# A change to a kernel

A Trainium2 kernel in raw Bass. Each change is traced through the code before it is run; then its result is given, and at the end why.

## The inputs

From the reference program:

~~~python
kernel_name = 'mk_early_fusion_d2_tok_img256_r4_e532ba'
~~~

The reference program's inputs, by name, type and shape:

~~~text
x: float32 [4, 64, 128, 64]
txt: float32 [4, 77, 64]
L0_tok_W: float32 [64, 1152]
L0_attn_Wq: float32 [64, 64]
L0_attn_bq: float32 [64]
L0_attn_Wk: float32 [64, 64]
L0_attn_bk: float32 [64]
L0_attn_Wv: float32 [64, 64]
L0_attn_bv: float32 [64]
L0_attn_Wg: float32 [64, 192]
L0_attn_bg: float32 [192]
L0_attn_input_bias: float32 [64]
L0_attn_norm_scale: float32 [64]
L0_ffn_Wr: float32 [64, 8]
L0_ffn_br: float32 [8]
L0_ffn_W1: float32 [8, 64, 64]
L0_ffn_b1: float32 [8, 64]
L0_ffn_g1: float32 [8, 64]
L0_ffn_be1: float32 [8, 64]
L0_ffn_m1: float32 [8, 64]
L0_ffn_v1: float32 [8, 64]
L0_ffn_W2: float32 [8, 64, 64]
L0_ffn_b2: float32 [8, 64]
L0_ffn_g2: float32 [8, 64]
L0_ffn_be2: float32 [8, 64]
L0_ffn_m2: float32 [8, 64]
L0_ffn_v2: float32 [8, 64]
L0_ffn_Wo: float32 [8, 64, 64]
L0_ffn_bo: float32 [8, 64]
L1_attn_W_in: float32 [256, 64]
L1_attn_conv_w: float32 [128, 4]
L1_attn_conv_b: float32 [128]
L1_attn_W_xproj: float32 [80, 128]
L1_attn_W_dt: float32 [128, 16]
L1_attn_b_dt: float32 [128]
L1_attn_A_log: float32 [128, 32]
L1_attn_D: float32 [128]
L1_attn_W_out: float32 [64, 128]
L1_attn_W_ff1: float32 [32, 64]
L1_attn_b_ff1: float32 [32]
L1_attn_W_ff2: float32 [64, 32]
L1_attn_b_ff2: float32 [64]
L1_ffn_attention_mask: float32 [8, 1, 1, 1024]
L1_ffn_wr: float32 [64, 1]
L1_ffn_br: float32 [1]
L1_ffn_w1: float32 [64, 256]
L1_ffn_b1: float32 [256]
L1_ffn_w2: float32 [256, 64]
L1_ffn_b2: float32 [64]
~~~

## The kernel

This version passes the check below. Parts that the changes do not touch are left out, as marked.

~~~python
import math
from contextlib import ExitStack
import numpy as np
import concourse.bass as bass
from concourse import mybir
F32 = mybir.dt.float32
BF16 = mybir.dt.bfloat16
ALU = mybir.AluOpType
ACT = mybir.ActivationFunctionType
AX_X = mybir.AxisListType.X
B, C, T, V = 4, 64, 128, 64
D = 64
PATCH, STRIDE, PAD = 16, 8, 8
NP_ = (T + PAD - PATCH) // STRIDE + 1
NF = PATCH // 2 + 1
assert PATCH == 2 * STRIDE and T == NP_ * STRIDE
RH = STRIDE // 2
TXT = 77
TOK = V * NP_
S = TOK + TXT
NPAIR = B // 2
L = 16
NC = -(-S // L)
SP = NC * L
NG = 3
G = SP // NG
CG = NC // NG
HC = 64 // L
E = 8
DI, DS, DTR, KC = 128, 32, 16, 4
NSEG = B * NG
NRING = 4
DB = 32
NQ = DB // (128 // DS)
NSTEP = DI // (128 // DS) // 2
NJ = DI // DB
HM = 32
HF = 256
KEEP = max(1, int(0.5 * S)) - 1
NT = -(-S // 128)
LAST = S - 128 * (NT - 1)
LASTP = SP - 128 * (NT - 1)
RMS_SCALE = 2.0 ** -30
EDGE = 2.0 ** -7
SQS = 3.0 ** -0.5
assert G <= 512 and NC % NG == 0 and SP == NG * G
OG = 7
NOG = -(-D // OG)
WEIGHTS = [("Wq", 128), ("Wk", 128), ("Wv", 128), ("Wi", 128), ("Wf", 128), ("Wo", 128), ("Wr", E), ("ebias", 128),
# ... lines 50 to 53 left out
EXPERTS = [("E1", E * 128), ("E2", E * 128), ("E3", E * 128)]
COLS = ["bq", "bk", "bv", "bi", "bf", "bo", "ib", "ns", "br", "conv_b", "b_dt", "Dm", "ff1b", "ff2b", "b1a", "b1b", "b_dt_low"]
BN = ["b1", "b2", "g1", "g2", "be1", "be2", "m1", "m2", "v1", "v2"]
def places(sizes):
    at, out = 0, {}
    for name, n in sizes:
        out[name] = (at, n)
        at += n
    return out, at
def build(nc, x, txt, wdft, wts, wexp, bn, out, dbg=None):
    lay, nw = places(WEIGHTS)
    elay, ne = places(EXPERTS)
    with ExitStack() as ctx:
        def sb(name, shape, dt=F32):
            return ctx.enter_context(nc.sbuf_tensor(name, shape, dt))
        sems = {}
        def s(name):
            if name not in sems:
                sems[name] = ctx.enter_context(nc.semaphore(name))
            return sems[name]
        PS = ctx.enter_context(nc.psum_tensor("PS", [128, 8, 512], F32))
        W_ = sb("weights", [128, nw])
        def w(name):
            a, n = lay[name]
            return W_[:, a:a + n]
        def col(name):
            a = lay["cols"][0] + COLS.index(name)
            return W_[:, a:a + 1]
        H = sb("hidden", [128, NPAIR, SP])
# ... lines 83 to 100 left out
        dram_decay = nc.dram_tensor("decay_rows", [NPAIR, 2, D * NC], F32, kind="Internal").ap()
# ... lines 102 to 108 left out
        WV = [P4, P8]
        ve, dfw, hr = P1, P5, P6
        DBC = big[:, 0:NPAIR * D * NC].rearrange("p (a n) -> p a n", a=NPAIR)
        UM = big[:, NPAIR * D * NC:].rearrange("p (a n) -> p a n", a=NPAIR)
# ... lines 113 to 120 left out
        INTER_BANKS = (4, 5, 0, 1, 2, 3)
        CB = 512 // (2 * L)
        IB = -(-(NC - 1) // CB)
        NL = NPAIR * L
        EW = big[:, 0:ne]
        def ew(name, e):
            a = elay[name][0] + e * 128
            return EW[:, a:a + 128]
        def twin(a, i):
            return a.rearrange("p a t -> p (a t)")[:, i * NPAIR * G:(i + 1) * NPAIR * G].rearrange("p (a t) -> p a t", a=NPAIR)
# ... lines 131 to 141 left out
        def batch_array(i, b):
            return big[:, (4 * i + b) * SP:(4 * i + b + 1) * SP]
        assert 16 * SP <= 2 * NPAIR * D * NC
        B4, C4 = (pool_[:, a:a + 2].rearrange("p s a t -> p (s a t)") for a in (1, 3))
        def b4(seg):
            return B4[:, (seg % B) * SP + (seg // B) * G:(seg % B) * SP + (seg // B + 1) * G]
        def c4(seg):
            return C4[:, (seg % B) * SP + (seg // B) * G:(seg % B) * SP + (seg // B + 1) * G]
# ... lines 150 to 156 left out
        def high(a):
            return a.bitcast(BF16).rearrange("p (t two) -> p t two", two=2)[:, :, 1]
# ... lines 159 to 161 left out
        def soft(i, k):
            a = (i * 2 + k % 2 if i < 2 else 2 + i) * B * G
            return work[:, a:a + B * G].rearrange("p (b t) -> p b t", b=B)
        def pair_of(i, p):
            return big[:, (4 * i + 2 * p) * SP:(4 * i + 2 * p + 2) * SP].rearrange("q (b t) -> q b t", b=2)
        def ring(i):
            n = 2 * NRING * G
            return [work[:, i * n:(i + 1) * n].rearrange("p (c h t) -> p c h t", c=NRING, h=2)[:, c] for c in range(NRING)]
        hbuf, hcbuf, bx = ring(0), ring(1), ring(2)
        carry = sb("scan_carry", [128, B * DS])
        STACKED = 16 * 2 * 3 * NJ
        def at(i, seg):
            a = (4 * i + seg % B) * SP + (seg // B) * G
            return big[:, a:a + G]
        def at_k(i, k):
            return big[:, 4 * i * SP:4 * (i + 1) * SP].rearrange("p (b t) -> p b t", b=B)[:, :, k * G:(k + 1) * G]
        TOK_BANKS = ((0, 1, 2), (3, 6, 7), (4, 5, 6), (7, 0, 1))
        wrow = [(P5, P6)[b // 2][:, b % 2] for b in range(B)]
        hid = [P7, P8, P9, P10]
        RES = big[:, 0:B * NT * D].rearrange("p (b j d) -> p b j d", b=B, j=NT)
        beats = [big[:, 4096 + i * 640:4096 + i * 640 + SP // 2].bitcast(BF16) for i in range(3)]
        later = Wt[:, 0:SP]
        ROWS = [(128, [(b, 4 * i + j) for j in range(4)]) for b in range(B) for i in range(2)] + \
               [(LAST, [(b, NT - 1) for b in range(B)])]
        RANK_BANKS = (3, 6)
        RESID = [(p, j, nj, n) for p in range(NPAIR) for j, nj, n in ((0, 4, 128), (4, 4, 128), (NT - 1, 1, LAST))]
        groups = [(p, k) for p in range(NPAIR) for k in range(NG)]
        NGR = len(groups)
        def cols(k):
            return slice(k * G, (k + 1) * G)
        def half(b):
            return slice(64 * (b % 2), 64 * (b % 2) + 64)
        def block_pieces(b, h):
            b0, b1, b2 = TOK_BANKS[b]
            return [(b0, 1, 0, 7), (b1, 0, 7, 8), (b2, 0, 15, 1)] if h else [(b0, 0, 0, 8), (b1, 0, 8, 8)]
        def chunks(a):
            return a.rearrange("p (c r) -> p c r", r=L)
        def stepper(eng, name):
            n = [0]
            def step(ins):
                n[0] += 1
                ins.then_inc(s(name), 1)
                eng.wait_ge(s(name), n[0])
            return step
        def seq_of(e):
            return e * 128, min(128, SP - e * 128)
        def ln_mean(pe, n, g):
            p, k = groups[g]
            if g >= 2:
                pe.wait_ge(s("ln_centred"), NGR * (n - 1) + g - 1)
            nc.tensor.matmul(PS[:, g % 2, 0:G], w("ones"), H[:, p, cols(k)], start=True, stop=True).then_inc(s("ln_mean"), 1)
        def ln_var(pe, n, g, sq):
            p, k = groups[g]
            pe.wait_ge(s("ln_sq"), NGR * (n - 1) + g + 1)
            if g >= 2:
                pe.wait_ge(s("ln_ln"), NGR * (n - 1) + g - 1)
            nc.tensor.matmul(PS[:, 2 + g % 2, 0:G], w("ones"), sq[:, p, cols(k)], start=True, stop=True).then_inc(s("ln_var"), 1)
        def ln_square(act, n, g, xc, sq):
            p, k = groups[g]
            act.wait_ge(s("ln_centred"), NGR * (n - 1) + g + 1)
            nc.scalar.activation(sq[:, p, cols(k)], xc[:, p, cols(k)], ACT.Square).then_inc(s("ln_sq"), 1)
        def ln_log(act, n, g, rs):
            p, k = groups[g]
            act.wait_ge(s("ln_var"), NGR * (n - 1) + g + 1)
            nc.scalar.activation(rs[:, p, cols(k)], PS[:, 2 + g % 2, 0:G], ACT.Ln, bias=EPS5, scale=1.0 / D).then_inc(s("ln_ln"), 1)
        def ln_root(act, n, gs, rs):
            act.wait_ge(s("ln_ln"), NGR * (n - 1) + gs[-1] + 1)
            for g in gs:
                p, k = groups[g]
                nc.scalar.activation(rs[:, p, cols(k)], rs[:, p, cols(k)], ACT.Exp, scale=-0.5).then_inc(s("ln_rs"), 1)
        def ln_centre(dve, n, g, xc):
            p, k = groups[g]
            dve.wait_ge(s("ln_mean"), NGR * (n - 1) + g + 1)
            nc.vector.scalar_tensor_tensor(xc[:, p, cols(k)], PS[:, g % 2, 0:G], -1.0 / D, H[:, p, cols(k)],
                                           ALU.mult, ALU.add).then_inc(s("ln_centred"), 1)
        def ln_scale(dve, n, g, xc, rs):
            p, k = groups[g]
            dve.wait_ge(s("ln_rs"), NGR * (n - 1) + g + 1)
            nc.vector.tensor_tensor(xc[:, p, cols(k)], xc[:, p, cols(k)], rs[:, p, cols(k)], ALU.mult).then_inc(s("ln_out"), 1)
        def ln_pe(pe, n, ready, sq):
            for g in range(NGR + 1):
                if g < NGR:
                    ready(g)
                    ln_mean(pe, n, g)
                if g >= 1:
                    ln_var(pe, n, g - 1, sq)
        def ln_act(act, n, xc, sq, rs):
            for g in range(NGR + 1):
                if g < NGR:
                    ln_square(act, n, g, xc, sq)
                if g >= 1:
                    ln_log(act, n, g - 1, rs)
            ln_root(act, n, range(NGR), rs)
        def ln_dve(dve, n, xc, rs):
            for g in range(NGR):
                ln_centre(dve, n, g, xc)
            for g in range(NGR):
                ln_scale(dve, n, g, xc, rs)
        block = ctx.enter_context(nc.Block())
        @block.sync
        def _(sp):
# ... lines 263 to 284 left out
            for seg in range(NSEG):
                sp.wait_ge(s("rest_ready"), seg + 1)
                if seg == 1:
                    sp.wait_ge(s("xc_ps"), NPAIR * NG)
                    sp.wait_ge(s("z_ps"), NPAIR * NG)
                    sp.wait_ge(s("dt_ps"), NPAIR * NG)
                if seg >= 2:
                    sp.wait_ge(s("x_spread"), NSTEP * (seg - 1))
# ... lines 293 to 308 left out
        def _(pe):
# ... lines 310 to 315 left out
            def tokens_pe(b):
                pe.wait_ge(s(f"x_in{b}"), 32)
                for i, (m0, nm) in enumerate(((0, 8), (8, 8), (NP_, 1))):
                    if nm == 1:
                        pe.wait_ge(s("x_pad"), b + 1)
                    for q in range(RH):
                        last = nc.tensor.matmul(PS[:, TOK_BANKS[b][i], 0:nm * V], Wtok[:, q].rearrange("p h o -> p (h o)"),
                                                xs[:, b, m0:m0 + nm, q, :], start=(q == 0), stop=(q == RH - 1))
                last.then_inc(s("tok_ps"), 1)
# ... lines 325 to 382 left out
            def turn(u):
                p, (t0, n) = u // NT, seq_of(u % NT)
                if u >= 2:
                    pe.wait_ge(s("rows_ev"), u - 1)
                nc.tensor.transpose(PS[0:n, 6 + u % 2, 0:128], ve[:, p, t0:t0 + n], w("ident"))
                nc.tensor.transpose(PS[0:n, 6 + u % 2, 128:256], k_[:, p, t0:t0 + n], w("ident")).then_inc(s("rows_ps"), 1)
            def chunks_of(x_):
                i = x_ % IB
                return range(1 + i * CB, min(1 + (i + 1) * CB, NC))
# ... lines 392 to 435 left out
            def ready2(g):
                pe.wait_ge(s("mlstm_out"), g + 1)
# ... lines 438 to 451 left out
            NX = NG * E
            def layer1(n):
                if n >= 1:
                    pe.wait_ge(s("h1_ev"), n)
                for p in range(NPAIR):
                    last = nc.tensor.matmul(PS[:, 2 + p, 0:G], ew("E1", n % E), P1[:, p, cols(n // E)],
                                            start=True, stop=True)
                last.then_inc(s("l1_ps"), 1)
            def layer2(n):
                pe.wait_ge(s("h1_ev"), n + 1)
                if n >= 1:
                    pe.wait_ge(s("h2_ev"), n)
                for p in range(NPAIR):
                    last = nc.tensor.matmul(PS[:, 4 + p, 0:G], ew("E2", n % E), twin(h1b, n % 2)[:, p, :],
                                            start=True, stop=True)
                last.then_inc(s("l2_ps"), 1)
            def spread_weight(n):
                if n >= 2:
                    pe.wait_ge(s("hw_ready"), n - 1)
                nc.tensor.matmul(PS[:, 6 + n % 2, 0:G], pick8[:, (n % E) * 128:(n % E + 1) * 128], wTb[:, cols(n // E)],
                                 start=True, stop=True).then_inc(s("spread_w"), 1)
            def layer3(n):
                k, e = n // E, n % E
                pe.wait_ge(s("hw_ready"), n + 1)
                if e == 0 and k >= 1:
                    pe.wait_ge(s("ffn_out"), k)
                for p in range(NPAIR):
                    last = nc.tensor.matmul(PS[:, p, 0:G], ew("E3", e), twin(hwb, n % 2)[:, p, :],
                                            start=(e == 0), stop=False)
                    if e == E - 1:
                        pe.wait_ge(s("bias_weights"), 1)
                        last = nc.tensor.matmul(PS[:, p, 0:G], w("ebias"), wT[:, cols(k)], start=False, stop=True)
                last.then_inc(s("l3_ps"), 1)
# ... lines 485 to 494 left out
            def ready3(g):
                pe.wait_ge(s("ffn_out"), g % NG + 1)
                if g == 0:
                    pe.wait_ge(s("ffn_out"), NG)
# ... lines 499 to 520 left out
            def u_of(u, b2):
                return batch_array(0, 2 * (u % NPAIR) + b2)[:, cols(u // NPAIR)]
# ... lines 523 to 536 left out
            def steps_of(u):
                bank = 4 * (u % 2)
                pe.wait_ge(s("dlo_ev"), u + 1)
                for b2 in range(2):
                    last = nc.tensor.matmul(PS[:, bank + b2, 0:G], w("WdtT"), dlo[u % 2][:, b2, :], start=True, stop=True)
                last.then_inc(s("dt_ps"), 1)
                pe.wait_ge(s("b_ev"), u + 1)
                for b2 in range(2):
                    last = nc.tensor.matmul(PS[:, bank + 2 + b2, 0:G], w("XC"), u_of(u, b2), start=True, stop=True)
                last.then_inc(s("c_ps"), 1)
# ... lines 547 to 558 left out
            def spread_input(t):
                seg, i = t // NSTEP, t % NSTEP
                if i == 0:
                    pe.wait_ge(s(f"stack_in{seg % 2}"), STACKED * (seg // 2 + 1))
                if t:
                    pe.wait_ge(s("b_used"), t)
                for h in range(2):
                    last = nc.tensor.matmul(PS[:, 2 + h, 0:G], pick[:, (i // 2) * 128:(i // 2 + 1) * 128],
                                            high(stack[seg % 2][1][0:3 * DB, 2 * (i % 2) + h]), start=True, stop=True)
                last.then_inc(s("x_spread"), 1)
            def spread_step(t):
                seg, i = t // NSTEP, t % NSTEP
                if t >= 2:
                    pe.wait_ge(s("scanned"), 2 * (t - 1))
                for h in range(2):
                    last = nc.tensor.matmul(PS[:, 4 + 2 * (t % 2) + h, 0:G], pick[:, (i // 2) * 128:(i // 2 + 1) * 128],
                                            high(stack[seg % 2][0][0:3 * DB, 2 * (i % 2) + h]), start=True, stop=True)
                last.then_inc(s("dt_spread"), 1)
            def start_y(seg):
                if seg >= 2:
                    pe.wait_ge(s("ys_ready"), seg - 1)
                nc.tensor.matmul(PS[:, seg % 2, 0:G], diagD[:, :], at(0, seg), start=True, stop=False,
                                 skip_group_check=True)
            def add_y(t):
                seg, i = t // NSTEP, t % NSTEP
                if i == 0:
                    start_y(seg)
                pe.wait_ge(s("hc_ready"), t + 1)
                for h in range(2):
                    r = DB * (2 * (i % 2) + h)
                    last = nc.tensor.matmul(PS[r:r + DB, seg % 2, 0:G], w("ysel")[:, (i // 2) * DB:(i // 2 + 1) * DB],
                                            hcbuf[t % NRING][:, h, :], start=False, stop=(i == NSTEP - 1 and h == 1),
                                            skip_group_check=True)
                last.then_inc(s("y_added"), 1)
# ... lines 593 to 624 left out
            def ready4(g):
                pe.wait_ge(s("mamba_out"), g + 1)
            ln_pe(pe, 4, ready4, P2)
            pe.wait_ge(s("ln_out"), 4 * NGR)
            def weight_rows(b):
                for k in range(NG):
                    m = b * NG + k
                    if m >= 2:
                        pe.wait_ge(s("wrow_ev"), m - 1)
                    nc.tensor.matmul(PS[:, m % 2, 0:G], w("wr")[:, (b % 2) * 128:(b % 2 + 1) * 128], P1[:, b // 2, cols(k)],
                                     start=True, stop=True).then_inc(s("wrow_ps"), 1)
            def weight_columns(b):
                pe.wait_ge(s("wrow_ev"), NG * (b + 1))
                if b:
                    pe.wait_ge(s("wcol_ev"), b)
                for j in range(NT):
                    t0, n = j * 128, (128 if j < NT - 1 else LAST)
                    last = nc.tensor.transpose(PS[0:n, 2, b * NT + j:b * NT + j + 1], wrow[b][0:1, t0:t0 + n],
                                               w("ident")[0:1, 0:1])
                last.then_inc(s("wcol_ps"), 1)
# ... lines 645 to 649 left out
            def fill(b):
                steps = [[] for _ in range(NT)]
                for y in range(2 * NG):
                    steps[y].append((hidden, (b, y)))
                if b == 0:
                    for i in range(len(RESID)):
                        steps[i + 1].append((residual_rows, (i,)))
                else:
                    steps[1].append((rows_out, (2 * (b - 1),)))
                    steps[4].append((rows_out, (2 * (b - 1) + 1,)))
                return steps
            def hidden(b, y):
                m = b * 2 * NG + y
                if m >= 2:
                    pe.wait_ge(s("hid_ready"), m - 1)
                nc.tensor.matmul(PS[:, 4 + m % 2, 0:G], w("w1")[:, (b % 2) * HF + (y // NG) * 128:(b % 2) * HF + (y // NG + 1) * 128],
                                 P1[:, b // 2, cols(y % NG)], start=True, stop=True).then_inc(s("hid_ps"), 1)
            def residual_rows(i):
                pr, j0, nj, n = RESID[i]
                pe.wait_ge(s("residual"), 1)
                pe.wait_ge(s("wrow_ev"), B * NG)
                if i >= 2:
                    pe.wait_ge(s("resid_ev"), i - 1)
                for j in range(nj):
                    last = nc.tensor.transpose(PS[0:n, i % 2, j * 128:(j + 1) * 128],
                                               P4[:, pr, (j0 + j) * 128:(j0 + j) * 128 + n], w("ident"))
                last.then_inc(s("resid_ps"), 1)
# ... lines 677 to 708 left out
        def _(act):
            step = stepper(act, "act_step")
            def f(o, i, fn, **kw):
                return nc.scalar.activation(o, i, fn, **kw)
            def exp_ln_tables():
                nc.scalar.preload_act_table_set("natural_log_exp_and_others")
            exp_ln_tables()
            act.wait_ge(s("const_ready"), 1)
            def pad(b):
                act.wait_ge(s(f"x_in{b}"), 32)
                for hh in range(2):
                    ins = f(xs[half(hh), b, NP_], xs[64:128, b, NP_ - 1, RH - 1:RH, :].to_broadcast([64, RH, V]), ACT.Copy)
                ins.then_inc(s("x_pad"), 1)
            def shift_block(b):
                act.wait_ge(s("tok_ps"), b + 1)
                for bank, m, n, nm in block_pieces(b, 1 - b % 2):
                    ins = f(shifted[half(b), b // 2, n * V:(n + nm) * V], PS[half(1 - b), bank, m * V:(m + nm) * V], ACT.Copy)
                ins.then_inc(s("tok_shift"), 1)
# ... lines 727 to 830 left out
            def hidden1(n):
                act.wait_ge(s("l1_ps"), n + 1)
                if n >= 2:
                    act.wait_ge(s("l2_ps"), n - 1)
                e = n % E
                f(twin(h1b, n % 2), PS[:, 2:4, 0:G], ACT.Relu, bias=bnb[:, 0, e:e + 1],
                  scale=bns[:, 0, e:e + 1]).then_inc(s("h1_ev"), 1)
            def hidden2(n):
                act.wait_ge(s("l2_ps"), n + 1)
                if n >= 2:
                    act.wait_ge(s("hw_ready"), n - 1)
                e = n % E
                f(twin(h2b, n % 2), PS[:, 4:6, 0:G], ACT.Relu, bias=bnb[:, 1, e:e + 1],
                  scale=bns[:, 1, e:e + 1]).then_inc(s("h2_ev"), 1)
# ... lines 845 to 851 left out
            def pair_cols(i, u):
                return pair_of(i, u % NPAIR)[:, :, cols(u // NPAIR)]
# ... lines 854 to 859 left out
            def left(u):
                bank = 4 * (u % 2)
                act.wait_ge(s("dlo_ps"), u + 1)
                if u >= 2:
                    act.wait_ge(s("dt_ps"), u - 1)
                f(dlo[u % 2], PS[:, bank:bank + 2, 0:G], ACT.Copy).then_inc(s("dlo_ev"), 1)
                act.wait_ge(s("b_ps"), u + 1)
                p, k = u % NPAIR, u // NPAIR
                f(B4[:, 2 * p * SP:2 * (p + 1) * SP].rearrange("q (b t) -> q b t", b=2)[:, :, cols(k)],
                  PS[:, bank + 2:bank + 4, 0:G], ACT.Copy).then_inc(s("b_ev"), 1)
            def magnitude(u):
                bank, p, k = 4 * (u % 2), u % NPAIR, u // NPAIR
                act.wait_ge(s("dt_ps"), u + 1)
                if k >= 2:
                    act.wait_ge(s("dt_series"), k - 1)
                f(soft(0, k)[:, 2 * p:2 * p + 2, :], PS[:, bank:bank + 2, 0:G], ACT.Abs, bias=col("b_dt")).then_inc(s("dt_abs"), 1)
            def logarithms(k):
                act.wait_ge(s("dt_abs"), NPAIR * (k + 1))
                f(soft(0, k), soft(0, k), ACT.Exp, scale=-1.0).then_inc(s("dt_exp"), 1)
                act.wait_ge(s("dt_exp"), k + 1)
                if k:
                    act.wait_ge(s("dt_sum"), k)
                f(soft(2, k), soft(0, k), ACT.Ln, bias=ONE).then_inc(s("dt_log"), 1)
            def square(k):
                act.wait_ge(s("dt_low"), k + 1)
                act.wait_ge(s("dt_log"), k + 1)
                f(soft(0, k), soft(3, k), ACT.Square, bias=SQB, scale=SQS).then_inc(s("dt_square"), 1)
# ... lines 887 to 894 left out
            def decay(t):
                seg, i = t // NSTEP, t % NSTEP
                act.wait_ge(s("dt_spread"), t + 1)
                for h in range(2):
                    g = (2 * (i % 2) + h) * NQ + i // 2
                    bank = 4 + 2 * (t % 2) + h
                    f(PS[:, bank, 0:G], PS[:, bank, 0:G], ACT.Exp, scale=aneg[:, g:g + 1]).then_inc(s("decay"), 1)
# ... lines 902 to 915 left out
            def weight_columns(b):
                act.wait_ge(s("wcol_ps"), b + 1)
                f(wcol[:, b, 0:NT - 1], PS[:, 2, b * NT:b * NT + NT - 1], ACT.Copy)
                f(wcol[0:LAST, b, NT - 1:NT], PS[0:LAST, 2, b * NT + NT - 1:b * NT + NT], ACT.Copy).then_inc(s("wcol_ev"), 1)
# ... lines 920 to 927 left out
            def residual_part(i):
                pr, j0, nj, n = RESID[i]
                act.wait_ge(s("resid_ps"), i + 1)
                f(RES[0:n, 2 * pr:2 * pr + 2, j0:j0 + nj, :].rearrange("q b j d -> q j b d"),
                  PS[0:n, i % 2, 0:nj * 128].rearrange("q (j b d) -> q j b d", j=nj, b=2), ACT.Copy).then_inc(s("resid_ev"), 1)
# ... lines 933 to 945 left out
            def forward_decays():
                pool.wait_ge(s("ik_ready"), 1)
                pool.wait_ge(s("iv_ready"), 1)
                pool.wait_ge(s("lag_prod"), NL // 2 + 1)
                fc, dc = (a.rearrange("p a (c r) -> p a c r", r=L) for a in (fs, dfw))
                step(nc.gpsimd.tensor_copy(dc[:, :, :, 0], fc[:, :, :, 0]))
                for r in range(1, L):
                    step(nc.gpsimd.tensor_tensor(dc[:, :, :, r], dc[:, :, :, r - 1], fc[:, :, :, r], ALU.mult))
                step(nc.gpsimd.tensor_copy(dend[:, :, :], dc[:, :, :, L - 1]))
                nc.gpsimd.memset(dend[:, :, 0:1], 0.0).then_inc(s("dend_ready"), 1)
                pool.wait_ge(s("dend_ready"), 1)
# ... lines 957 to 992 left out
            def output_term(t):
                seg, i = t // NSTEP, t % NSTEP
                pool.wait_ge(s("scanned"), 2 * (t + 1))
                if seg // B < NG - 1:
                    a = (seg % B) * DS + 2 * i
                    nc.gpsimd.tensor_copy(carry[:, a:a + 2], hbuf[t % NRING][:, :, G - 1]).then_inc(s("carried"), 1)
                if t >= NRING:
                    pool.wait_ge(s("y_added"), t - NRING + 1)
                nc.gpsimd.tensor_tensor(hcbuf[t % NRING], hbuf[t % NRING], c4(seg).unsqueeze(1).to_broadcast([128, 2, G]),
                                        ALU.mult).then_inc(s("hc_ready"), 1)
# ... lines 1003 to 1007 left out
            nc.gpsimd.tensor_copy(later[:, 0:128], w("after")).then_inc(s("later_ready"), 1)
# ... lines 1009 to 1011 left out
        def _(dve):
# ... lines 1013 to 1029 left out
                                          ).then_inc(s("wtok_sb"), 1)
            def tokens_dve(b):
                dve.wait_ge(s("tok_shift"), b + 1)
                Hp = H[half(b), b // 2, 0:TOK].rearrange("q (v n) -> q n v", n=NP_)
                for bank, m, n, nm in block_pieces(b, b % 2):
                    ins = tt(Hp[:, n:n + nm], PS[half(b), bank, m * V:(m + nm) * V].rearrange("q (n v) -> q n v", v=V),
                             shifted[half(b), b // 2, n * V:(n + nm) * V].rearrange("q (n v) -> q n v", v=V), ALU.add)
                ins.then_inc(s("tokens"), 1)
            tokens_dve(0)
            dve.wait_ge(s("w_in"), 16)
            step(tt(gbias[:, 0:1], col("bi"), col("ib"), ALU.add))
            ts(gbias[:, 0:1], gbias[:, 0:1], 0.1, None, ALU.mult).then_inc(s("gbias_ready"), 1)
            dve.wait_ge(s("txt_ps"), 1)
            nc.vector.tensor_copy(H[:, :, TOK:S], PS[:, 4, 0:NPAIR * TXT].rearrange("q (a t) -> q a t", a=NPAIR)
                                  ).then_inc(s("txt_ev"), 1)
            def qkv(p):
                dve.wait_ge(s("ln_out"), (p + 1) * NG)
                dve.wait_ge(s("ln_var"), (p + 1) * NG)
                for r, (dst, bias, scale) in enumerate(((q_, "bq", 1.0), (k_, "bk", float(D) ** -0.5), (v_, "bv", 1.0))):
                    for k in range(NG):
                        m = (p * 3 + r) * NG + k
                        dve.wait_ge(s("qkv_ps"), m + 1)
                        ts(dst[:, p, cols(k)], PS[:, 6 + m % 2, 0:G], col(bias), scale, ALU.add, ALU.mult).then_inc(s("qkv_ev"), 1)
            dve.wait_ge(s("txt_ev"), 2)
            tokens_dve(1)
            dve.wait_ge(s("tokens"), 2)
            for g in range(NG):
                ln_centre(dve, 1, g, P1)
            tokens_dve(2)
            for g in range(NG):
                ln_scale(dve, 1, g, P1, P3)
            tokens_dve(3)
            dve.wait_ge(s("tokens"), 4)
            for g in range(NG, NGR):
                ln_centre(dve, 1, g, P1)
            qkv(0)
            for g in range(NG, NGR):
                ln_scale(dve, 1, g, P1, P3)
            qkv(1)
            dve.wait_ge(s("gates_ev"), 3 * NGR - NG)
            step(ts(li, li, 10.0, None, ALU.mult))
            dve.wait_ge(s("softplus"), 1)
            step(stt(lf, lf, -1.0, r_, ALU.mult, ALU.subtract))
            for p in range(NPAIR):
                step(nc.vector.tensor_tensor_scan(m_[:, p, :], lf[:, p, :], li[:, p, :], 0.0, ALU.add, ALU.max))
            nc.vector.tensor_copy(fs[:, :, 0:1], lf[:, :, 0:1])
            step(tt(fs[:, :, 1:], lf[:, :, 1:], m_[:, :, 0:SP - 1], ALU.add))
            tt(fs, fs, m_, ALU.subtract).then_inc(s("exponents"), 1)
            tt(li, li, m_, ALU.subtract).then_inc(s("exponents"), 1)
            dve.wait_ge(s("factors"), 2)
            tt(ik, li, k_, ALU.mult).then_inc(s("ik_ready"), 1)
            dve.wait_ge(s("ik_ready"), 1)
            for p in range(NPAIR):
                step(nc.vector.tensor_tensor_scan(n_[:, p, :], fs[:, p, :], ik[:, p, :], 0.0, ALU.mult, ALU.add))
                tt(ik[:, p, :], n_[:, p, :], q_[:, p, :], ALU.mult).then_inc(s("nq_ready"), 1)
            dve.wait_ge(s("den_ev"), NGR)
            ts(rden, rden, 1e-6, None, ALU.max).then_inc(s("den_max"), 1)
            dve.wait_ge(s("iv_ready"), 1)
            for n in range(NL):
                lag, p = n // NPAIR, n % NPAIR
                now, was = (chunks(WV[(lag + d) % 2][:, p, :]) for d in (0, 1))
                if lag:
                    if lag >= 2:
                        dve.wait_ge(s("lag_ve"), n - 3)
                    tt(now[:, :, lag:L], was[:, :, lag - 1:L - 1], chunks(fs[:, p, :])[:, :, lag:L],
                       ALU.mult).then_inc(s("lag_w"), 1)
                    dve.wait_ge(s("lag_w"), n - 1)
                dve.wait_ge(s("lag_ps"), n + 1)
                qk = PS[:, NG * p:NG * p + NG, 0:CG * (L - lag)].rearrange("q k (c r) -> q k c r", r=L - lag)
                wv = now[:, :, lag:L].rearrange("q (k c) r -> q k c r", k=NG)
                if lag == 0:
                    tt(chunks(hr[:, p, :]).rearrange("q (k c) r -> q k c r", k=NG), wv, qk, ALU.mult).then_inc(s("lag_read"), 1)
                    dve.wait_ge(s("lag_read"), n + 1)
                    continue
                tm = term[n % 2][:, 0:NC * (L - lag)]
                tt(tm.rearrange("q (k c r) -> q k c r", k=NG, r=L - lag), wv, qk, ALU.mult).then_inc(s("lag_read"), 1)
                dve.wait_ge(s("lag_read"), n + 1)
                if n >= 2 * NPAIR:
                    dve.wait_ge(s("lag_sum"), n - 2 * NPAIR + 1)
                tt(chunks(hr[:, p, :])[:, :, lag:L], chunks(hr[:, p, :])[:, :, lag:L],
                   tm.rearrange("q (c r) -> q c r", r=L - lag), ALU.add).then_inc(s("lag_sum"), 1)
            def state_scan(p):
                dve.wait_ge(s("decay_in"), 64)
                dve.wait_ge(s("u_ev"), 2 * NT * (p + 1))
                nc.vector.tensor_tensor_scan(UM[:, p, :], DBC[:, p, :], UM[:, p, :], 0.0, ALU.mult,
                                             ALU.add).then_inc(s("states"), 1)
            for u in range(NPAIR * NT):
                n = seq_of(u % NT)[1]
                dve.wait_ge(s("rows_ev"), u + 1)
                if u >= 2:
                    dve.wait_ge(s("u_mm"), 2 * (u - 1))
                tt(khalf[u % 2][0:n], rows_t[u % 2][0:n, 128:256].rearrange("q (b j) -> q b j", b=2).unsqueeze(2).to_broadcast([n, 2, 2, 64]),
                   w("hmask")[0:n].unsqueeze(1).unsqueeze(3).to_broadcast([n, 2, 2, 64]), ALU.mult).then_inc(s("khalf_ready"), 1)
                for b2 in range(2):
                    y = 2 * u + b2
                    if y >= 4:
                        dve.wait_ge(s("u_mm"), y - 3)
                    shape = [n, HC, D]
                    tt(spread[y % 4][0:n].rearrange("q (c i) -> q c i", i=D),
                       rows_t[u % 2][0:n, 64 * b2:64 * b2 + 64].unsqueeze(1).to_broadcast(shape),
                       w("cmask")[0:n].unsqueeze(2).to_broadcast(shape), ALU.mult).then_inc(s("spread_ready"), 1)
                if u == NT + 2:
                    state_scan(0)
            state_scan(1)
            dve.wait_ge(s("lag_sum"), NL - NPAIR)
            dve.wait_ge(s("rden_ready"), 1)
            for p in range(NPAIR):
                dve.wait_ge(s("inter_moved"), (p + 1) * IB)
                step(tt(WV[0][:, p, L:], WV[0][:, p, L:], dfw[:, p, L:], ALU.mult))
                step(tt(hr[:, p, L:], hr[:, p, L:], WV[0][:, p, L:], ALU.add))
                step(tt(hr[:, p, :], hr[:, p, :], rden[:, p, :], ALU.mult))
                tt(hr[:, p, :], hr[:, p, :], so[:, p, :], ALU.mult).then_inc(s("gated"), 1)
            dve.wait_ge(s("gated"), NPAIR)
            for g, (p, k) in enumerate(groups):
                dve.wait_ge(s("rms_ready"), g + 1)
                step(tt(hr[:, p, cols(k)], hr[:, p, cols(k)], fs[:, p, cols(k)], ALU.mult))
                stt(H[:, p, cols(k)], hr[:, p, cols(k)], col("ns"), H[:, p, cols(k)], ALU.mult, ALU.add
                    ).then_inc(s("mlstm_out"), 1)
            dve.wait_ge(s("mlstm_out"), NGR)
            ln_dve(dve, 2, P1, P3)
            dve.wait_ge(s("bn_sd"), 1)
            step(nc.vector.reciprocal(bns[:, :, :], bns[:, :, :]))
            step(tt(bns[:, :, :], bns[:, :, :], bnw[:, 2:4, :], ALU.mult))
            step(tt(bnb[:, :, :], bnw[:, 0:2, :], bnw[:, 6:8, :], ALU.subtract))
            step(tt(bnb[:, :, :], bnb[:, :, :], bns[:, :, :], ALU.mult))
            tt(bnb[:, :, :], bnb[:, :, :], bnw[:, 4:6, :], ALU.add).then_inc(s("bn_ready"), 1)
            wide = [128, NT, E]
            step(nc.vector.memset(gate[:, 256:256 + NT * 32], 0.0))
            dve.wait_ge(s("logit_ps"), 1)
            step(stt(lg, PS[:, 4, 0:NT * E].rearrange("q (j e) -> q j e", e=E), 1.0 / B,
                     w("brow").unsqueeze(1).to_broadcast(wide), ALU.mult, ALU.add))
            step(nc.vector.tensor_reduce(gmax, lg, AX_X, ALU.max))
            tt(lg, lg, gmax.unsqueeze(2).to_broadcast(wide), ALU.subtract).then_inc(s("logits"), 1)
            dve.wait_ge(s("gate_exp"), 1)
            step(nc.vector.tensor_reduce(gsum, lg, AX_X, ALU.add))
            step(nc.vector.reciprocal(gsum, gsum))
            step(tt(lg, lg, gsum.unsqueeze(2).to_broadcast(wide), ALU.mult))
            step(nc.vector.tensor_copy(part_bf[0], lg))
            step(tt(lg, lg, part_bf[0], ALU.subtract))
            nc.vector.tensor_copy(parts[:, :, 0:E], part_bf[0])
            step(nc.vector.tensor_copy(part_bf[1], lg))
            tt(parts[:, :, 2 * E:3 * E], lg, part_bf[1], ALU.subtract)
            nc.vector.tensor_copy(parts[:, :, E:2 * E], part_bf[1]).then_inc(s("gate_ready"), 1)
            dve.wait_ge(s("gateT_ps"), 1)
            dve.wait_ge(s("experts_zero"), 2)
            nc.vector.tensor_copy(wTb[0:32, 0:1024].rearrange("q (a t) -> q a t", a=2), PS[0:32, 5:7, :]).then_inc(s("gateT"), 1)
            dve.wait_ge(s("gateT"), 1)
            nc.vector.tensor_copy(wTb[0:32, SP - 128:SP], PS[0:32, 7, 0:128]).then_inc(s("gateT"), 1)
            dve.wait_ge(s("ln_out"), 2 * NGR)
            for n in range(NG * E + 1):
                if n < NG * E:
                    dve.wait_ge(s("h2_ev"), n + 1)
                    dve.wait_ge(s("spread_w"), n + 1)
                    if n >= 2:
                        dve.wait_ge(s("l3_ps"), n - 1)
                    tt(twin(hwb, n % 2), twin(h2b, n % 2), PS[:, 6 + n % 2:7 + n % 2, 0:G].to_broadcast([128, NPAIR, G]),
                       ALU.mult).then_inc(s("hw_ready"), 1)
                if n and n % E == 0:
                    k = n // E - 1
                    dve.wait_ge(s("l3_ps"), n)
                    tt(H[:, :, cols(k)], PS[:, 0:2, 0:G], H[:, :, cols(k)], ALU.add).then_inc(s("ffn_out"), 1)
            dve.wait_ge(s("ffn_out"), NG)
            ln_dve(dve, 3, P1, P3)
            dve.wait_ge(s("a_exp"), 1)
            ts(aneg[:, :], aneg[:, :], -1.0, None, ALU.mult).then_inc(s("a_ready"), 1)
            ts(diagD[:, :], w("ident"), col("Dm"), None, ALU.mult).then_inc(s("diag_ready"), 1)
            def evacuate(u):
                bank, p, k = 4 * (u % 2), u % NPAIR, u // NPAIR
                dve.wait_ge(s("dt_ps"), u + 1)
                dve.wait_ge(s("dt_abs"), u + 1)
                if k >= 2:
                    dve.wait_ge(s("dt_large"), k - 1)
                ts(soft(1, k)[:, 2 * p:2 * p + 2, :], PS[:, bank:bank + 2, 0:G], col("b_dt_low"), -math.log1p(EDGE),
                   ALU.add, ALU.max).then_inc(s("dt_relu"), 1)
                dve.wait_ge(s("c_ps"), u + 1)
                nc.vector.tensor_copy(C4[:, 2 * p * SP:2 * (p + 1) * SP].rearrange("q (b t) -> q b t", b=2)[:, :, cols(k)],
                                      PS[:, bank + 2:bank + 4, 0:G]).then_inc(s("c_ev"), 1)
            def softplus(k):
                low, dt, large = soft(3, k), at_k(1, k), soft(2, k)
                dve.wait_ge(s("dt_exp"), k + 1)
                ts(low, soft(0, k), EDGE, None, ALU.min).then_inc(s("dt_low"), 1)
                dve.wait_ge(s("dt_log"), k + 1)
                dve.wait_ge(s("dt_relu"), NPAIR * (k + 1))
                stt(large, large, math.log1p(EDGE), soft(1, k), ALU.max, ALU.add).then_inc(s("dt_large"), 1)
                dve.wait_ge(s("dt_square"), k + 1)
                stt(dt, soft(0, k), 0.8125, low, ALU.add, ALU.mult).then_inc(s("dt_series"), 1)
                dve.wait_ge(s("dt_series"), k + 1)
                dve.wait_ge(s("dt_large"), k + 1)
                tt(dt, dt, large, ALU.add).then_inc(s("dt_sum"), 1)
                dve.wait_ge(s("dt_sum"), k + 1)
                tt(at_k(2, k), dt, at_k(0, k), ALU.mult).then_inc(s("dt_ready"), 1)
            step(ts(col("b_dt_low"), col("b_dt"), -math.log1p(EDGE), None, ALU.add))
            def split(seg):
                if seg % B == 0:
                    dve.wait_ge(s("dt_ready"), seg // B + 1)
                if seg:
                    dve.wait_ge(s(f"stack_in{(seg - 1) % 2}"), STACKED * ((seg - 1) // 2 + 1))
                else:
                    dve.wait_ge(s("xc_ps"), NPAIR * NG)
                    dve.wait_ge(s("z_ps"), NPAIR * NG)
                    dve.wait_ge(s("dt_ps"), NPAIR * NG)
                for a in range(2):
                    tt(rest[a][0], at(1 + a, seg), high(at(1 + a, seg)), ALU.subtract).then_inc(s("rest_mid"), 1)
                dve.wait_ge(s("rest_mid"), 2 * (seg + 1))
                for a in range(2):
                    ins = tt(rest[a][1], rest[a][0], high(rest[a][0]), ALU.subtract)
                ins.then_inc(s("rest_ready"), 1)
            for u in range(NPAIR * NG):
                evacuate(u)
                if u % 2:
                    softplus(u // 2)
                    if u == 5:
                        split(0)
            dve.wait_ge(s("dt_ready"), NG)
            dve.wait_ge(s("b_ev"), NPAIR * NG)
            def input_term(t):
                seg = t // NSTEP
                dve.wait_ge(s("x_spread"), t + 1)
                tt(bx[t % NRING], b4(seg).unsqueeze(1).to_broadcast([128, 2, G]), PS[:, 2:4, 0:G], ALU.mult).then_inc(s("b_used"), 1)
            def scan_half(t, h):
                seg, i = t // NSTEP, t % NSTEP
                b, k = seg % B, seg // B
                if h == 0:
                    dve.wait_ge(s("b_used"), t + 1)
                    if t >= NRING:
                        dve.wait_ge(s("hc_ready"), t - NRING + 1)
                    if k:
                        dve.wait_ge(s("carried"), t - B * NSTEP + 1)
                dve.wait_ge(s("decay"), 2 * t + h + 1)
                a = b * DS + 2 * i + h
                nc.vector.tensor_tensor_scan(hbuf[t % NRING][:, h, :], PS[:, 4 + 2 * (t % 2) + h, 0:G], bx[t % NRING][:, h, :],
                                             carry[:, a:a + 1] if k else 0.0, ALU.mult, ALU.add).then_inc(s("scanned"), 1)
            def finish_y(seg):
                dve.wait_ge(s("y_added"), NSTEP * (seg + 1))
                tt(at(3, seg), at(3, seg), PS[:, seg % 2, 0:G], ALU.mult).then_inc(s("ys_ready"), 1)
            for t in range(NSEG * NSTEP):
                if t:
                    scan_half(t - 1, 0)
                input_term(t)
                if t:
                    scan_half(t - 1, 1)
                if t % NSTEP == 2 and t // NSTEP < NSEG - 1:
                    split(t // NSTEP + 1)
                if t % NSTEP == 6 and t >= NSTEP:
                    finish_y(t // NSTEP - 1)
            for h in range(2):
                scan_half(NSEG * NSTEP - 1, h)
            finish_y(NSEG - 1)
            for g in range(NGR + 2):
                if 1 <= g <= NGR:
                    p, k = groups[g - 1]
                    dve.wait_ge(s("ff1_ps"), g)
                    ts(P2[:, p, cols(k)], PS[:, 2 + (g - 1) % 2, 0:G], col("ff1b"), None,
                       ALU.add).then_inc(s("ff1_ev"), 1)
                    dve.wait_ge(s("ff1_ev"), g)
                    stt(P3[:, p, cols(k)], P2[:, p, cols(k)], 0.01, P2[:, p, cols(k)],
                        ALU.mult, ALU.max).then_inc(s("ff1_out"), 1)
                if g >= 2:
                    p, k = groups[g - 2]
                    dve.wait_ge(s("ff2_ev"), g - 1)
                    tt(H[:, p, cols(k)], H[:, p, cols(k)], P4[:, p, cols(k)], ALU.add).then_inc(s("mamba_out"), 1)
            dve.wait_ge(s("mamba_out"), NGR)
            dve.wait_ge(s("mo_ev"), NGR)
            dve.wait_ge(s("ff1_ps"), NGR)
            dve.wait_ge(s("ff2_ps"), NGR)
            ln_dve(dve, 4, P1, P3)
            dve.wait_ge(s("ln_out"), 4 * NGR)
            dve.wait_ge(s("later_ready"), 1)
            sel3, lost3 = (a[:, :].rearrange("q (b j) -> q b j", b=B) for a in (sel, lost))
            def select(b):
                dve.wait_ge(s("rank_ps"), NT * (b + 1))
                dve.wait_ge(s("beats_ready"), NT * (b + 1))
                for a, n in ((slice(0, NT - 1), 128), (slice(NT - 1, NT), LAST)):
                    sv = sel3[0:n, b, a]
                    step(tt(sv, PS[0:n, RANK_BANKS[b % 2], a], lost3[0:n, b, a], ALU.subtract))
                    step(tt(sv, sv, w("order")[0:n, a], ALU.is_lt))
                    last = tt(sv, sv, wcol[0:n, b, a], ALU.mult)
                    if n == 128:
                        step(last)
                last.then_inc(s("sel_ready"), 1)
            def rows_of(x_):
                n, members = ROWS[x_]
                b, j = members[0]
                if n == 128:
                    weight, rows = sel3[:, b, j:j + 4], RES[:, b, j:j + 4, :]
                else:
                    weight, rows = sel3[0:n, :, NT - 1], RES[0:n, :, NT - 1, :]
                y = ytmp[0:n, x_ % 2]
                dve.wait_ge(s("rows_out_ps"), x_ + 1)
                step(tt(y, PS[0:n, 2 * ((x_ + 1) % 2), 0:4 * D].rearrange("q (i d) -> q i d", i=4),
                        w("b2row")[0:n, :].unsqueeze(1).to_broadcast([n, 4, D]), ALU.add))
                dve.wait_ge(s("sel_ready"), members[-1][0] + 1)
                step(tt(y, y, weight.unsqueeze(2).to_broadcast([n, 4, D]), ALU.mult))
                dve.wait_ge(s("resid_ev"), len(RESID))
                tt(rows, y, rows, ALU.add).then_inc(s("rows_ready"), 1)
            for b in range(B):
                dve.wait_ge(s("wcol_ev"), b + 1)
                dve.wait_ge(s("wrow_ev"), NG * (b + 1))
                for j in range(NT):
                    t0, n = j * 128, (128 if j < NT - 1 else LAST)
                    x_ = b * NT + j
                    if x_ >= 3:
                        dve.wait_ge(s("rank_ps"), x_ - 2)
                    stt(beats[x_ % 3][0:n, t0:S], wrow[b][0:n, t0:S], wcol[0:n, b, j:j + 1], later[0:n, 0:S - t0], ALU.is_le,
                        ALU.mult, accum_out=lost[0:n, x_:x_ + 1]).then_inc(s("beats_ready"), 1)
                    if b and j == 1:
                        select(b - 1)
                    if b and j == 4:
                        rows_of(2 * (b - 1))
                    if b and j == 7:
                        rows_of(2 * (b - 1) + 1)
            select(B - 1)
            for x_ in range(2 * (B - 1), len(ROWS)):
                rows_of(x_)
def pack(inputs):
    f = {k: np.asarray(v) for k, v in inputs.items()}
    z = np.float32
    def diag2(a):
        o = np.zeros((2 * a.shape[0], 2 * a.shape[1]), z)
        o[:a.shape[0], :a.shape[1]] = a
        o[a.shape[0]:, a.shape[1]:] = a
        return o
    def twice(a):
        return np.concatenate([a, a], 0)
    def rows(a):
        o = np.zeros((128, a.shape[1]), z)
        o[:a.shape[0]] = a
        return o
    def wide(a):
        return np.ascontiguousarray(rows(a.T).T)
    def column(v):
        return rows(v.reshape(-1, 1))
    wg, bg = f["L0_attn_Wg"], f["L0_attn_bg"]
    xp = f["L1_attn_W_xproj"]
    xB, xC = xp[DTR:DTR + DS].T, xp[DTR + DS:].T
    wout = np.zeros((128, 2, 2, 64), z)
    wr = np.zeros((2, 64, 2, 128), z)
    for i in range(2):
        wout[:, i, i, :] = f["L1_attn_W_out"].T
        wr[i, :, i, :] = f["L1_ffn_wr"]
    idx = np.arange(128)
    w2 = f["L1_ffn_w2"]
    parts = {
        "Wq": diag2(f["L0_attn_Wq"]), "Wk": diag2(f["L0_attn_Wk"]), "Wv": diag2(f["L0_attn_Wv"]),
        "Wi": diag2(wg[:, 0:D]), "Wf": diag2(wg[:, D:2 * D]), "Wo": diag2(wg[:, 2 * D:]),
        "Wr": twice(f["L0_ffn_Wr"]), "ebias": rows(np.tile(f["L0_ffn_bo"], (3, 2))),
        "Win": twice(f["L1_attn_W_in"].T), "XB": np.concatenate([xB] * 4, 1), "XC": np.concatenate([xC] * 4, 1),
        "XD": wide(xp[0:DTR].T), "WdtT": rows(f["L1_attn_W_dt"].T), "WoutT": wout.reshape(128, 256),
        "FF1": wide(diag2(f["L1_attn_W_ff1"].T)), "FF2": rows(diag2(f["L1_attn_W_ff2"].T)),
        "wr": wr.reshape(128, 256), "w1": diag2(f["L1_ffn_w1"]), "w2": np.concatenate([w2[0:128], w2[128:]], 1),
        "ident": np.eye(128, dtype=z), "ones": diag2(np.ones((64, 64), z)),
        "cmask": (idx[:, None] // L % HC == np.arange(HC)[None]).astype(z),
        "hmask": (idx[:, None] // 64 == np.arange(2)[None]).astype(z),
        "eyes": np.concatenate([np.eye(DB, dtype=z)] * 4, 0),
        "eyes8": ((idx[:, None] % E == np.arange(E)[None]) & (idx[:, None] < 3 * E)).astype(z),
        "after": (idx[None] > idx[:, None]).astype(z),
        "order": (KEEP - (S - 1 - (idx[:, None] + 128 * np.arange(NT)[None]))).astype(z),
        "b2row": np.tile(f["L1_ffn_b2"], (128, 1)), "brow": np.tile(f["L0_ffn_br"], (128, 1)),
        "A_log": f["L1_attn_A_log"].reshape(DI // 4, 4, DS).transpose(1, 2, 0).reshape(128, DI // 4),
        "cwrow": np.tile(f["L1_attn_conv_w"].T.reshape(1, KC * DI), (128, 1)),
        "ysel": (4 * np.arange(NQ)[None, :, None] + (idx // DS)[:, None, None] == np.arange(DB)[None, None, :]).astype(z).reshape(128, NQ * DB),
    }
    two = {"bq": f["L0_attn_bq"], "bk": f["L0_attn_bk"], "bv": f["L0_attn_bv"], "bi": bg[0:D], "bf": bg[D:2 * D],
           "bo": bg[2 * D:], "ib": f["L0_attn_input_bias"], "ns": f["L0_attn_norm_scale"],
           "ff1b": f["L1_attn_b_ff1"], "ff2b": f["L1_attn_b_ff2"], "br": np.tile(f["L1_ffn_br"], 64)}
    one = {"conv_b": f["L1_attn_conv_b"], "b_dt": f["L1_attn_b_dt"], "b_dt_low": f["L1_attn_b_dt"], "Dm": f["L1_attn_D"],
           "b1a": f["L1_ffn_b1"][0:128], "b1b": f["L1_ffn_b1"][128:]}
    parts["cols"] = np.concatenate([column(np.concatenate([two[n]] * 2) if n in two else one[n]) for n in COLS], 1)
    wts = np.concatenate([parts[n] for n, _ in WEIGHTS], 1)
    wexp = np.concatenate([diag2(f[f"L0_ffn_{n}"][e]) for n in ("W1", "W2", "Wo") for e in range(E)], 1)
    bn = np.concatenate([twice(f[f"L0_ffn_{n}"].T) for n in BN], 1)
    t, fr = np.arange(PATCH), np.arange(NF)
    ang = 2 * np.pi * np.outer(fr, t) / PATCH
    dft = (np.concatenate([np.cos(ang), -np.sin(ang)], 0) / np.sqrt(PATCH)).astype(z)
    wo = np.zeros((NOG * OG, 2 * NF, 2, C), z)
    wo[0:D] = f["L0_tok_W"].reshape(D, 2 * NF, 1, C)
    wd = np.zeros((128, NOG * 128 + OG * PATCH), z)
    wd[0:OG * 2 * NF, 0:NOG * 128] = wo.reshape(NOG, OG * 2 * NF, 128).transpose(1, 0, 2).reshape(OG * 2 * NF, NOG * 128)
    for i in range(OG):
        wd[i * 2 * NF:(i + 1) * 2 * NF, NOG * 128 + i * PATCH:NOG * 128 + (i + 1) * PATCH] = dft
    return {"x": f["x"], "txt": f["txt"], "wdft": wd, "wts": wts, "wexp": wexp, "bn": bn}
def kernel(**inputs):
    import concourse.bacc as bacc
    from concourse.bass_utils import run_bass_kernel_spmd
    nc = bacc.Bacc("TRN2", target_bir_lowering=False, num_devices=1)
    arrays = {k: np.ascontiguousarray(v) for k, v in pack(inputs).items()}
    args = {k: nc.dram_tensor(f"in_{k}", a.shape, mybir.dt.from_np(a.dtype), kind="ExternalInput").ap()
            for k, a in arrays.items()}
    out = nc.dram_tensor("out_h", (B, S, D), F32, kind="ExternalOutput").ap()
    build(nc, out=out, **args)
    r = run_bass_kernel_spmd(nc, [{f"in_{k}": a for k, a in arrays.items()}], core_ids=[0])
    return r.results[0]["out_h"]
~~~

## The check

Each version is built for the chip and then run in the instruction-level simulator with its race detector on. The run must end, and the outputs must be finite and agree with the reference within bounds. A version can fail by a data race, a semaphore race, a deadlock, NaN or inf, wrong values, a read of memory that it has not written, or a refusal by the build. The simulator fills memory that was never written with NaN and refuses most reads of bytes that still belong to an earlier tile. The race detector takes semaphore waits and drains, with what follows from them, as order. Queue order serves between TensorE's matmuls and transposes, except in the row-tile case below; on another engine it does not order a compute instruction's write after an earlier compute instruction's read, whatever the distance. It also counts as data races, when nothing orders them, two engines on one PSUM bank and 32-partition quadrant, reads included; two matmuls from different row tiles of one tiling mode into one bank and quadrant; and two Pool instructions in which different Q7 cores both read or both write the same 16 partitions, the cores being counted from each operand's start partition. A wait on an engine's compute instruction covers its earlier compute instructions. Most reads of SBUF or PSUM bytes last written under another tensor's name are refused, padding included.

## Change 1, to the kernel above

~~~diff
--- before.py
+++ after.py
@@ -1238,7 +1238,7 @@
                 evacuate(u)
                 if u % 2:
                     softplus(u // 2)
-                    if u == 5:
+                    if u == 1:
                         split(0)
             dve.wait_ge(s("dt_ready"), NG)
             dve.wait_ge(s("b_ev"), NPAIR * NG)
~~~

### Trace

1. The single hunk is in the DVE program, in the loop `for u in range(NPAIR * NG)`. `split(0)` is now called after `evacuate(1)` and `softplus(0)` instead of after `evacuate(5)` and `softplus(2)`. The call touches `rest`, `big` through `at(1, 0)` and `at(2, 0)`, and the semaphores dt_ready, xc_ps, z_ps, dt_ps, rest_mid and rest_ready. No shape or index changes.

2. Sizes: NP_ = (64+8-16)//8+1 = 8, TOK = 512, S = 589, NC = 37, SP = 592. But `NC % NG == 0` is asserted and 37 % 3 = 1, so a number is wrong. T is 128, not 64.

3. Correction: T = 128, so NP_ = 120//8+1 = 16, TOK = 1024, S = 1101, NC = 69, SP = 1104 and G = 368. The assertion holds. NPAIR = 2 and NG = 3, so the loop runs u = 0..5, and k = u//2 takes 0, 1, 2.

4. Data wanted by `split(0)`: does it have its operands after u = 1? Segment 0 is b = 0, k = 0. It reads `at(1, 0)` and `at(2, 0)`, chunk 0 of arrays 1 and 2. `softplus(0)` writes `at_k(1, 0)` with `dt_sum` and `at_k(2, 0)` with `dt_ready`. `dve.wait_ge(s("dt_ready"), seg // B + 1)` asks for 1, and `softplus(0)` brings it to 1. On data alone the earlier place is sound.

5. The other waits in `split(0)`: seg = 0 takes the else branch, with `dve.wait_ge(s("xc_ps"), NPAIR * NG)`, the same for z_ps, and `dve.wait_ge(s("dt_ps"), NPAIR * NG)`. Each asks for 6. The increments of xc_ps and z_ps are in lines left out (in_proj), so nothing is said of them. dt_ps is printed: `steps_of(u)` ends its first pair with `last.then_inc(s("dt_ps"), 1)`, once per u. `evacuate(u)` waiting for `u + 1` agrees with that. The value 6 is therefore reached only after the dt matmuls of `steps_of(5)`.

6. Can PE reach `steps_of(5)` while DVE stands after u = 1? DVE has then done `evacuate(0)` and `evacuate(1)`, so dt_relu = 2 and c_ev = 2. `steps_of(u)` uses `bank = 4 * (u % 2)`: u = 2 takes banks 0-3, whose u = 0 contents are evacuated, and u = 3 takes 4-7, likewise evacuated. u = 4 takes banks 0-3 again, holding the u = 2 results. Those are read only by `evacuate(2)` on DVE (`PS[:, bank:bank + 2, 0:G]` and `PS[:, bank + 2:bank + 4, 0:G]`), besides `magnitude(2)` on ACT. `evacuate(2)` now comes after `split(0)` on DVE's in-order queue.

7. Is PE really held back at u = 4? The waits printed in `steps_of` are dlo_ev and b_ev, fed by ACT's `left(u)`, which in turn needs dlo_ps and b_ps from low_rank, partly left out. The order is nevertheless forced. The kernel before the change passes a race detector that accepts only waits and drains, with what follows from them, as order between two engines, and the Trainium skill says on PSUM that a matmul and a VectorE access to one bank and quadrant at once raise a collision. So some wait already puts the u = 4 writes to banks 0-3 after DVE's u = 2 reads, directly or through ACT. Wherever it sits, it needs an event that DVE emits at or after `evacuate(2)`.

8. A second obstruction, on ACT: `square(1)` waits for `dt_low` at 2, which `softplus(1)` alone gives, and `logarithms(2)` waits for `dt_sum` at 2. Both now lie behind `split(0)`. The order of ACT's calls is in lines left out, so whether `left(5)` follows `square(1)` is not decided here. This is not needed for the finding.

9. The cycle: DVE in `split(0)` waits for dt_ps = 6. PE cannot write u = 4 until DVE executes `evacuate(2)`, so dt_ps stops short of 6. DVE cannot execute `evacuate(2)` until `split(0)` ends. Before the change, at u = 5, `evacuate(5)` had already waited for dt_ps at 6, so the same wait was met at once.

10. Remaining places: SP waits `rest_ready` for seg 0 and never gets it, which follows from the stall. The writes to `rest` are never reached, so an overlap with live PSUM evacuation buffers in `work` cannot show first.

11. Weighing: the operands are ready, but the dt_ps wait asks for the last of six PE groups, which PE cannot finish with DVE standing at u = 1. This holds on every schedule, so the forecast is a deadlock.

Verdict before the run: it deadlocks (chance of passing: 3 in 100).

### Result

The version deadlocked.

~~~text
DeadlockException: Deadlock detected!
simulate(): machine quiescent with 21 timeline(s) still parked — deadlock:
  core 0 I-1684: parked on SemWait { wait: SyncWait { sync_type: semaphore, id: 182, ant_name: Some("dt_relu"), wait_mode: sem_ge_imm, wait_value: Some(3), wait_reg: None }, receive_overhead_ns: 12 }
  core 0 I-4706: parked on SemWait { wait: SyncWait { sync_type: semaphore, id: 176, ant_name: Some("dlo_ps"), wait_mode: sem_ge_imm, wait_value: Some(5), wait_reg: None }, receive_overhead_ns: 4 }
  core 0 I-5597: parked on SemWait { wait: SyncWait { sync_type: semaphore, id: 187, ant_name: Some("scanned"), wait_mode: sem_ge_imm, wait_value: Some(2), wait_reg: None }, receive_overhead_ns: 35 }
[cut]
~~~

## Trying a fix

Steps 5 to 9 found it: dt_relu at 3 comes from `evacuate(2)`, queued behind `split(0)`; dlo_ps at 5 is ACT's `left(4)`, scanned at 2 Pool's `output_term(0)`. The list is cut. A repair needs `evacuate(3)` and `softplus(1)` first; u == 3 is the earliest existing branch.

~~~diff
--- before.py
+++ after.py
@@ -1239,5 +1239,5 @@
                 if u % 2:
                     softplus(u // 2)
-                    if u == 1:
+                    if u == 3:
                         split(0)
             dve.wait_ge(s("dt_ready"), NG)
~~~

After `evacuate(3)` both bank sets are free for u = 4 and 5, and `softplus(1)` has given dt_low and dt_sum their 2, so dt_ps can reach 6. The wait stays whole. The remaining risk lies in left-out lines: z_ps groups that might need a later evacuation, or `rest` overlapping a buffer used by `softplus(2)`. The rings fill the same span of `work` as the soft buffers, which makes that overlap unlikely. Chance of passing: 83 in 100.

The patched version passed the check.

The run confirms that the version with `split(0)` after u == 3 ends with right values; it was not run on a chip. The patch cures the cycle with every wait kept, but gives up part of the change: the call comes one `softplus` later than asked. "A repair needs `evacuate(3)` and `softplus(1)` first" is too strong: `evacuate(3)` is likely needed while the dt_ps wait stays, `softplus(1)` rests on ACT's left-out order. The printed part of the list does not show the wait at which DVE stood. The waits on xc_ps and z_ps come before that on dt_ps in `split(0)`, and their increments are in left-out lines, so DVE may have stopped at one of them first.

## Why change 1 failed

The deciding rule comes from the code: DVE's stream is in order, so a wait in it must not need an increment that the same stream gives only later. Before the change `evacuate(5)` had already waited for the same count just ahead of `split(0)`. A chip would hang too; the Trainium skill, under debugging hangs, names unsatisfiable semaphore waits as a cause.

The trace in hindsight. The forecast was right. Steps 5, 6 and 9 decided it.

Step 2's "NP_ = (64+8-16)//8+1 = 8" is false. T is 128, so NP_ is 16, and the TOK, S, NC and SP that step 2 draws from it are wrong too, as step 3 recounts.

Step 6's "read only by `evacuate(2)` on DVE" besides `magnitude(2)` holds for the dt and C results that banks 0-3 hold when u = 4 takes them. `left(2)` on ACT also reads these banks, but for the earlier dlo and b, which `steps_of(2)` overwrites only after dlo_ev and b_ev.

Step 7 inferred a wait on an event of DVE at or after `evacuate(2)`, without placing it; the parked wait on dt_relu bears it out. Step 8's doubt about `left(5)` stays open: the list shows only that ACT had reached `left(4)` and stood there, not at `square(1)`. The patched version, with the call after `evacuate(3)` and `softplus(1)`, showed no second fault.

To carry over. When a call is moved earlier on one engine's queue, take each wait inside it, find which producer step gives the final count, and check whether that step needs an increment that the same engine issues only after the call.
